# A change to a kernel

A Trainium2 kernel in Tile for eight cores. Each change is traced through the code before it is run; then its result is given, and at the end why.

## The inputs

From the reference program:

~~~python
kernel_name = 'mk_macaron_d2_jaxref_r8_f95d7f'
~~~

The reference program's inputs, by name, type and shape, before any split over the cores:

~~~text
L0_attn_x: bfloat16 [32, 256, 128]
L0_attn_Wq: bfloat16 [128, 128]
L0_attn_bq: bfloat16 [128]
L0_attn_Wd: bfloat16 [128, 32]
L0_attn_bd: bfloat16 [32]
L0_attn_Wu: bfloat16 [32, 256]
L0_attn_bu: bfloat16 [256]
L0_attn_Wo: bfloat16 [128, 128]
L0_attn_bo: bfloat16 [128]
L0_ffn_weight: bfloat16 [128, 128]
L0_ffn_aux_weight1: bfloat16 [128, 128]
L0_ffn_aux_weight2: bfloat16 [128, 128]
L0_ffn_bias: bfloat16 [128]
L1_attn_Q: bfloat16 [64, 128, 16]
L1_attn_K: bfloat16 [64, 128, 16]
L1_attn_V: bfloat16 [64, 128, 16]
L1_attn_W: bfloat16 [128, 64, 16]
L1_ffn_w_freq_real: bfloat16 [128, 128]
L1_ffn_w_freq_imag: bfloat16 [128, 128]
L1_ffn_bias: bfloat16 [128]
~~~

## The kernel

This version passes the check below.

~~~python
import numpy as np
import concourse.bass as bass
from concourse import mybir
AF = mybir.ActivationFunctionType
OP = mybir.AluOpType
BF = mybir.dt.bfloat16
F32 = mybir.dt.float32
I32 = mybir.dt.int32
PSUM = bass.MemoryType.PSUM
NB, H = 4, 16
GROUPS = [list(range(8))]
def input_shard_spec():
    return {"L0_attn_x": (("core_a", "core_b", "hbm"), None, None)}
def _consts():
    import ml_dtypes
    bf = ml_dtypes.bfloat16
    n = np.arange(128)
    ang = 2.0 * np.pi * ((n[:, None] * n[None, :]) % 128) / 128.0
    c, s = np.cos(ang), np.sin(ang)
    ident = np.eye(128)
    center = ident - 1.0 / 128.0
    onesk = np.full((128, 128), 1.0 / 128.0)
    cc, scn = c @ center, s @ center
    blk = (n[:, None] // 8 == n[None, :] // 8).astype(np.float64)
    blk16 = blk[:, ::8]
    arr = np.concatenate([ident, center, onesk, 0.5 * ident, blk, blk16, c, s, cc, scn, scn, -cc], axis=1)
    return arr.astype(np.float32).astype(bf)
class K:
    pass
def kernel(tc, ins, outs):
    nc = tc.nc
    k = K()
    out = outs[0]
    cdram = nc.inline_tensor(_consts(), name="consts")
    nc.scalar.preload_act_table_set("exp_and_others")
    with (
        tc.tile_pool(name="w", bufs=1) as wp,
        tc.tile_pool(name="act", bufs=4) as ap_,
        tc.tile_pool(name="wk", bufs=2) as wk,
        tc.tile_pool(name="pt", bufs=6) as ptp,
        tc.tile_pool(name="ps", bufs=2, space=PSUM) as ps,
    ):
        xin = ins["L0_attn_x"][:, :, :].rearrange("b (t p) d -> p (b t) d", p=128)
        x0 = wp.tile([128, 2 * NB, 128], BF, name="x0")
        nc.sync.dma_start(out=x0[:, 0:4], in_=xin[:, 0:4])
        cst = wp.tile([128, 11 * 128 + 16], BF, name="cst")
        nc.scalar.dma_start(out=cst[:, 0:656], in_=cdram[:, 0:656])
        nc.sync.dma_start(out=x0[:, 4:8], in_=xin[:, 4:8])
        ident, center, onesk, half_i, blk = (cst[:, i * 128 : (i + 1) * 128] for i in range(5))
        blkall = cst[:, 512:656]
        C, S = cst[:, 656:784], cst[:, 784:912]
        cs, sc = cst[:, 912:1168], cst[:, 1168:1424]
        def load(name, shape, src, eng):
            t = wp.tile(shape, BF, name=name)
            eng.dma_start(out=t[:], in_=src)
            return t
        def col(name, n, eng):
            return load(name + "_c", [n, 1], ins[name][:].unsqueeze(1), eng)
        def bcast(name, n, eng):
            return load(name + "_b", [128, n], ins[name][:].unsqueeze(0).to_broadcast([128, n]), eng)
        w1 = load("w1", [128, 128], ins["L0_ffn_weight"][:, :], nc.scalar)
        w2 = load("w2", [128, 128], ins["L0_ffn_aux_weight1"][:, :], nc.scalar)
        w3 = load("w3", [128, 128], ins["L0_ffn_aux_weight2"][:, :], nc.sync)
        bf_c = col("L0_ffn_bias", 128, nc.gpsimd)
        wq = load("wq", [128, 128], ins["L0_attn_Wq"][:, :], nc.sync)
        wd = load("wd", [128, 32], ins["L0_attn_Wd"][:, :], nc.scalar)
        wu = load("wu", [32, 256], ins["L0_attn_Wu"][:, :], nc.sync)
        bq_c = col("L0_attn_bq", 128, nc.gpsimd)
        bd_c = col("L0_attn_bd", 32, nc.gpsimd)
        bu = bcast("L0_attn_bu", 256, nc.gpsimd)
        wo = load("wo", [128, 128], ins["L0_attn_Wo"][:, :], nc.sync)
        bo_c = col("L0_attn_bo", 128, nc.gpsimd)
        nc.scalar.dma_start(out=cst[:, 656:1424], in_=cdram[:, 656:1424])
        wr = load("wr", [128, 128], ins["L1_ffn_w_freq_real"][:, :], nc.sync)
        wi = load("wi", [128, 128], ins["L1_ffn_w_freq_imag"][:, :], nc.sync)
        b1_c = col("L1_ffn_bias", 128, nc.gpsimd)
        b_1 = bcast("L1_ffn_bias", 128, nc.gpsimd)
        qk = wp.tile([128, 2048], BF, name="qk")
        nc.sync.dma_start(out=qk[0:64, :], in_=ins["L1_attn_Q"][:, :, :].rearrange("q d h -> q (d h)"))
        nc.sync.dma_start(out=qk[64:128, :], in_=ins["L1_attn_K"][:, :, :].rearrange("q d h -> q (d h)"))
        v2 = wp.tile([128, 2048], BF, name="v2")
        vflat = ins["L1_attn_V"][:, :, :].rearrange("q d h -> q (d h)")
        nc.sync.dma_start(out=v2[0:64, :], in_=vflat)
        nc.sync.dma_start(out=v2[64:128, 0:2047], in_=vflat[:, 1:2048])
        nc.gpsimd.memset(v2[64:128, 2047:2048], 0.0)
        wt = load("wt", [128, 1024], ins["L1_attn_W"][:, :, :].rearrange("d v h -> d (v h)"), nc.sync)
        BANK = 2048
        where = {"S": (0, 2, 2), "mm": (4, 3, 1), "t": (7, 1, 1), "w": (6, 2, 1), "q": (4, 2, 1), "z": (7, 1, 1)}
        for i in range(NB):
            where[f"c{i}"] = (i, 1, 1)
        def mmtile(name, shape=(128, 512), dt=F32, tag="mm"):
            bank0, bufs, banks = where[tag]
            t = ps.tile(
                [128, banks * BANK // (4 if dt == F32 else 2)], dt, name=name, tag=tag, offset=bank0 * BANK, bufs=bufs
            )
            if len(shape) == 2:
                return t[:, 0 : shape[1]]
            if len(shape) == 3:
                return t[:, 0 : shape[1] * shape[2]].rearrange("p (a b) -> p a b", b=shape[2])
            return t[:, 0 : shape[1] * shape[2] * shape[3]].rearrange(
                "p (a b c) -> p a b c", b=shape[2], c=shape[3]
            )
        def sb(name, shape, dt=BF):
            return wp.tile(shape, dt, name=name)
        def f32col(name, src, mul=1.0):
            t = sb(name, [128, 1], F32)
            nc.vector.tensor_scalar(t[:], src[:], mul, None, op0=OP.mult)
            return t
        def prep_ffn():
            p = mmtile("p_t", (128, 128), BF, "w")
            nc.tensor.transpose(p[:], w2[:], ident)
            w2T = sb("w2T", [128, 128])
            nc.vector.tensor_copy(w2T[:], p[:])
            pc = mmtile("p_w1T", tag="w")
            nc.tensor.matmul(pc[:, 0:128], lhsT=w1[:], rhs=center, start=True, stop=True)
            w1T = sb("w1T", [128, 128])
            nc.scalar.copy(w1T[:], pc[:, 0:128])
            p2 = mmtile("p_w23", tag="w")
            nc.tensor.matmul(p2[:, 0:128], lhsT=w2T[:], rhs=w3[:], start=True, stop=True)
            w23 = sb("w23", [128, 128])
            nc.vector.tensor_copy(w23[:], p2[:, 0:128])
            p3 = mmtile("p_w123", tag="w")
            nc.tensor.matmul(p3[:, 0:128], lhsT=w1T[:], rhs=w23[:], start=True, stop=True)
            k.wf = sb("wf", [128, 128])
            nc.vector.tensor_copy(k.wf[:], p3[:, 0:128])
            k.bf = f32col("bf", bf_c)
        def prep_attn0():
            p = mmtile("p_wdT", tag="w")
            nc.tensor.matmul(p[0:32, 0:128], lhsT=wd[:], rhs=center, start=True, stop=True)
            wdT = sb("wdT", [32, 128])
            nc.vector.tensor_copy(wdT[:], p[0:32, 0:128])
            bdb = sb("bdb", [32, 128])
            nc.vector.tensor_copy(bdb[:], bd_c[:].to_broadcast([32, 128]))
            p2 = mmtile("p_wdu", tag="w")
            nc.tensor.matmul(p2[:, 0:256], lhsT=wdT[:], rhs=wu[:], start=True, stop=True)
            nc.tensor.matmul(p2[:, 256:512], lhsT=bdb[:], rhs=wu[:], start=True, stop=True)
            k.wkv = sb("wkv", [128, 2, 16, 8])
            k.bkv = sb("bkv", [128, 2, 16, 8])
            nc.vector.tensor_copy(k.wkv[:], p2[:, 0:256].rearrange("p (h two e) -> p two h e", two=2, e=8))
            nc.vector.tensor_tensor(
                k.bkv[:].rearrange("p two h e -> p h two e"),
                p2[:, 256:512].rearrange("p (h two e) -> p h two e", two=2, e=8),
                bu[:].rearrange("p (h two e) -> p h two e", two=2, e=8),
                op=OP.add,
            )
            p3 = mmtile("p_wq", tag="w")
            nc.tensor.matmul(p3[:, 0:128], lhsT=center, rhs=wq[:], start=True, stop=True)
            k.wqc = sb("wqc", [128, 128])
            nc.scalar.copy(k.wqc[:], p3[:, 0:128])
            k.wo2 = sb("wo2", [128, 128])
            nc.vector.tensor_scalar(k.wo2[:], wo[:], 2.0, None, op0=OP.mult)
            k.bo2 = f32col("bo2", bo_c, 2.0)
            k.bq = f32col("bq", bq_c)
        def prep_fft():
            p = mmtile("p_ab", tag="w")
            nc.tensor.matmul(p[:, 0:256], lhsT=wr[:], rhs=cs, start=True, stop=False)
            nc.tensor.matmul(p[:, 0:256], lhsT=wi[:], rhs=sc, start=False, stop=True)
            ab = sb("ab", [128, 256])
            nc.scalar.copy(ab[:], p[:, 0:256])
            p2 = mmtile("p_m", tag="w")
            nc.tensor.matmul(p2[:, 0:128], lhsT=ab[:, 0:128], rhs=C, start=True, stop=False)
            nc.tensor.matmul(p2[:, 0:128], lhsT=ab[:, 128:256], rhs=S, start=False, stop=True)
            k.m1 = sb("m1", [128, 128])
            nc.vector.tensor_scalar(k.m1[:], p2[:, 0:128], 1.0 / 128.0, None, op0=OP.mult)
            k.m2 = sb("m2", [128, 128])
            nc.vector.tensor_scalar(k.m2[:], k.m1[:], 0.5, None, op0=OP.mult)
            k.b2 = sb("b2", [128, 128])
            nc.vector.tensor_scalar(k.b2[:], b_1[:], 0.5, None, op0=OP.mult)
            k.b1 = f32col("b1", b1_c)
        def prep_attn1():
            k.wqT = sb("wqT", [128, 16, 64])
            k.wkT = sb("wkT", [128, 16, 64])
            k.wvT = sb("wvT", [128, 1024])
            k.wp = sb("wpT", [128, 8, 128])
            wt2 = sb("wt2", [128, 16, 64])
            with tc.issue_after(k.at_atT):
                for g in range(4):
                    hs = slice(4 * g, 4 * g + 4)
                    nc.scalar.copy(wt2[:, hs, :], wt[:].rearrange("p (v h) -> p h v", h=16)[:, hs, :])
            qkv = qk[:].rearrange("p (d h) -> p d h", h=16)
            for g in range(2):
                p = mmtile(f"p_qk{g}", (128, 1024), BF, "w")
                for i in range(8):
                    nc.tensor.transpose(p[:, i * 128 : (i + 1) * 128], qkv[:, :, g * 8 + i], ident)
                pv = p[:].rearrange("p (i two e) -> p two i e", i=8, two=2)
                nc.vector.tensor_copy(k.wqT[:, g * 8 : g * 8 + 8, :], pv[:, 0])
                nc.vector.tensor_copy(k.wkT[:, g * 8 : g * 8 + 8, :], pv[:, 1])
                yield
            v2v = v2[:].rearrange("p (d h) -> p d h", h=16)
            p = mmtile("p_v", (128, 1024), BF, "w")
            for j in range(8):
                nc.tensor.transpose(p[:, j * 128 : (j + 1) * 128], v2v[:, :, 2 * j], ident)
            nc.vector.tensor_copy(k.wvT[:], p[:])
            yield
            p = mmtile("p_w", (128, 1024), BF, "w")
            for j in range(8):
                nc.tensor.transpose(
                    p[:, j * 128 : (j + 1) * 128], wt2[:, 2 * j : 2 * j + 2, :].rearrange("p a e -> p (a e)"), ident
                )
            nc.vector.tensor_scalar(
                k.wp[:], p[:].rearrange("p (j d) -> p j d", j=8), 0.125, None, op0=OP.mult
            )
            yield
        def newx(nm="X"):
            return ap_.tile([128, 256], BF, name=nm, bufs=2)
        def bank(name, tag, dt=F32):
            return mmtile(name, (128, 512), dt, tag)
        def norm(X, tag, exact=False):
            p = bank("p_n", tag)
            nc.tensor.matmul(p[:, 0:256], lhsT=center, rhs=X, start=True, stop=True)
            sq = wk.tile([128, 256], BF, name=f"sq_{tag}")
            nc.scalar.activation(sq[:], p[:, 0:256], AF.Square)
            if exact:
                xc = wk.tile([128, 256], BF, name=f"xc_{tag}")
                nc.scalar.copy(xc[:], p[:, 0:256])
                X = xc[:]
            yield
            for t in range(2):
                nc.tensor.matmul(
                    p[:, 256 + t : 257 + t], lhsT=sq[:, t * 128 : (t + 1) * 128], rhs=onesk[:, 0:1],
                    start=True, stop=True,
                )
            pair = tag[0] == "c"
            i = 2 * int(tag[1]) % 4 if pair else 0
            if i == 0:
                k.ve[tag] = wk.tile([128, 4], F32, name=f"ve_{tag}")
                k.rs[tag] = wk.tile([128, 4], BF, name=f"rs_{tag}")
            first = f"c{int(tag[1]) // 2 * 2}" if pair else tag
            ve, rs_t = k.ve[first], k.rs[first]
            nc.vector.tensor_scalar(ve[:, i : i + 2], p[:, 256:258], 4e-5, None, op0=OP.add)
            if not pair or i == 2:
                nc.gpsimd.tensor_tensor(rs_t[:, 0 : i + 2], ve[:, 0 : i + 2], k.mhalf[:, 0 : i + 2], op=OP.pow)
            rs = rs_t[:, i : i + 2]
            yield
            if not pair:
                yield
            for t in range(2):
                nc.tensor.matmul(
                    p[:, 256 + t * 128 : 384 + t * 128], lhsT=rs[:, t : t + 1].to_broadcast([128, 128]), rhs=ident,
                    start=True, stop=True,
                )
            xn = ap_.tile([128, 256], BF, name=f"xn3_{tag}", bufs=1) if exact else wk.tile([128, 256], BF, name=f"xn_{tag}")
            nc.vector.tensor_tensor(xn[:], X, p[:, 256:512], op=OP.mult)
            yield
            return xn
        def ffn0(X, tag):
            xn = yield from norm(X[:], tag)
            p = bank("p_f", tag)
            k.at_ffn = nc.tensor.matmul(p[:, 0:256], lhsT=k.wf[:], rhs=xn[:], start=True, stop=True).ins
            s = wk.tile([128, 256], BF, name=f"s_{tag}")
            nc.scalar.activation(s[:], p[:, 0:256], AF.Tanh, bias=k.bf[:])
            xo = newx(f"X_{tag}")
            nc.vector.tensor_tensor(xo[:], s[:], X[:], op=OP.add)
            yield
            return xo
        def ffn1(X, tag):
            xn = yield from norm(X[:], tag)
            p = bank("p_f", tag)
            nc.tensor.matmul(p[:, 0:256], lhsT=k.m1[:], rhs=xn[:], start=True, stop=True)
            xo = newx(f"X3_{tag}")
            nc.vector.scalar_tensor_tensor(xo[:], p[:, 0:256], k.b1[:], X[:], op0=OP.add, op1=OP.add)
            yield
            return xo
        def attn0(X, tag):
            xn = yield from norm(X[:], tag)
            pk = bank("pk", tag)
            pkv = pk.rearrange("p (t two e) -> p t two e", t=2, two=2)
            for t in range(2):
                o = pk[:, t * 256 : (t + 1) * 256]
                nc.tensor.matmul(o, lhsT=onesk, rhs=k.bkv[:].rearrange("p a h e -> p (a h e)"), start=True, stop=False)
                nc.tensor.matmul(
                    o, lhsT=xn[:, t * 128 : (t + 1) * 128],
                    rhs=k.wkv[:].rearrange("p a h e -> p (a h e)"), start=False, stop=True,
                )
            ke = wk.tile([128, 2, 128], BF, name=f"ke_{tag}")
            nc.scalar.activation(ke[:], pkv[:, :, 0, :], AF.Exp)
            kr = wk.tile([128, 2, 128], BF, name=f"kr_{tag}")
            nc.scalar.activation(kr[:], pkv[:, :, 0, :], AF.Relu)
            va = wk.tile([128, 2, 144], BF, name=f"va_{tag}")
            nc.gpsimd.memset(va[:, :, 128:144], 1.0)
            nc.scalar.copy(va[:, :, 0:128], pkv[:, :, 1, :])
            kf = wk.tile([128, 2, 128], BF, name=f"kf_{tag}")
            nc.vector.scalar_tensor_tensor(kf[:], ke[:], 1.0, kr[:], op0=OP.min, op1=OP.add)
            yield
            pq = bank("pq", "q")
            k.at_q = nc.tensor.matmul(pq[:, 0:256], lhsT=k.wqc[:], rhs=xn[:], start=True, stop=True).ins
            qe = wk.tile([128, 256], BF, name=f"qe_{tag}")
            nc.scalar.activation(qe[:], pq[:, 0:256], AF.Exp, bias=k.bq[:])
            qr = wk.tile([128, 256], BF, name=f"qr_{tag}")
            nc.scalar.activation(qr[:], pq[:, 0:256], AF.Relu, bias=k.bq[:])
            qf = wk.tile([128, 256], BF, name=f"qf_{tag}")
            nc.vector.scalar_tensor_tensor(qf[:], qe[:], 1.0, qr[:], op0=OP.min, op1=OP.add)
            pc = bank("pc", tag)
            for t in range(2):
                nc.tensor.matmul(pc[:, 0:144], lhsT=kf[:, t], rhs=va[:, t], start=(t == 0), stop=(t == 1))
            ctx = wk.tile([128, 144], BF, name=f"ctx_{tag}")
            nc.vector.tensor_tensor(ctx[:], pc[:, 0:144], blkall, op=OP.mult)
            yield
            po = bank("po", tag)
            for t in range(2):
                nc.tensor.matmul(
                    po[:, t * 256 : t * 256 + 144], lhsT=qf[:, t * 128 : (t + 1) * 128], rhs=ctx[:], start=True, stop=True
                )
            pov = po.rearrange("p (t e) -> p t e", t=2)
            rd = wk.tile([128, 2, 16], F32, name=f"rd_{tag}")
            nc.vector.tensor_scalar(rd[:], pov[:, :, 128:144], 1e-6, None, op0=OP.add)
            rd2 = wk.tile([128, 2, 16], F32, name=f"rd2_{tag}")
            nc.vector.reciprocal(rd2[:], rd[:])
            at = wk.tile([128, 2, 16, 8], BF, name=f"at_{tag}")
            nc.vector.tensor_tensor(
                at[:], pov[:, :, 0:128].rearrange("p t (h e) -> p t h e", e=8),
                rd2[:].unsqueeze(3).to_broadcast([128, 2, 16, 8]), op=OP.mult,
            )
            pt = bank("p_at", tag, BF)
            for t in range(2):
                nc.tensor.transpose(
                    pt[:, t * 128 : (t + 1) * 128], at[:, t].rearrange("p h e -> p (h e)"), ident
                )
            atT = wk.tile([128, 256], BF, name=f"atT_{tag}")
            k.at_atT = nc.scalar.copy(atT[:], pt[:, 0:256]).ins
            yield
            p = bank("p_o", tag)
            nc.tensor.matmul(p[:, 0:256], lhsT=k.wo2[:], rhs=atT[:], start=True, stop=True)
            xo = newx(f"X_{tag}")
            nc.vector.scalar_tensor_tensor(xo[:], p[:, 0:256], k.bo2[:], X[:], op0=OP.add, op1=OP.add)
            yield
            return xo
        def pre(b, tag):
            pT = bank("pT0", tag, BF)
            for t in range(2):
                nc.tensor.transpose(pT[:, t * 128 : (t + 1) * 128], x0[:, 2 * b + t], ident)
            X = newx(f"X_{tag}")
            nc.vector.tensor_scalar(X[:], pT[:, 0:256], 2.0, None, op0=OP.mult)
            yield
            X = yield from ffn0(X, tag)
            X = yield from attn0(X, tag)
            X = yield from ffn0(X, tag)
            X = yield from ffn1(X, tag)
            k.X3[b] = X
            k.xn3[b] = yield from norm(X[:], tag, exact=True)
        okc = wp.tile([128, NB], F32, name="okc")
        k.X3, k.xn3 = {}, {}
        def cols(d, b):
            return d[b][:]
        def proj(b):
            xT = cols(k.xn3, b)
            qT = ap_.tile([128, 8, 256], BF, name="qT", bufs=2)
            kT = ap_.tile([128, 8, 256], BF, name="kT", bufs=2)
            va = ap_.tile([128, 2, 16, 65], BF, name="vaug", bufs=3)
            k.qkv[b] = (qT, kT, va)
            nc.gpsimd.memset(va[:, :, :, 64:65], 1.0)
            for jj in range(4):
                for w, dst in ((k.wqT, qT), (k.wkT, kT)):
                    p = mmtile("p_qkp", tag="mm")
                    for i in range(2):
                        j = jj * 2 + i
                        nc.tensor.matmul(
                            p[:, i * 256 : (i + 1) * 256],
                            lhsT=w[:, 2 * j : 2 * j + 2, :].rearrange("p a e -> p (a e)"),
                            rhs=xT, start=True, stop=True,
                        )
                    o = dst[:, jj * 2 : jj * 2 + 2, :]
                    pi = p[:].rearrange("p (i n) -> p i n", i=2)
                    if w is k.wkT:
                        nc.scalar.copy(o, pi)
                    else:
                        nc.vector.tensor_copy(o, pi)
                    yield
                if jj < 2:
                    for t in range(2):
                        p = mmtile("p_vp", tag="mm")
                        nc.tensor.matmul(
                            p[:], lhsT=xT[:, t * 128 : (t + 1) * 128], rhs=k.wvT[:, jj * 512 : (jj + 1) * 512],
                            start=True, stop=True,
                        )
                        o = va[:, t, jj * 8 : jj * 8 + 8, 0:64]
                        pi = p[:].rearrange("p (h e) -> p h e", h=8)
                        if t == 0:
                            nc.scalar.copy(o, pi)
                        else:
                            nc.vector.tensor_copy(o, pi)
                        yield
        def yT_part(yT, yn, jj):
            pT = mmtile("p_yT", (128, 2, 256), BF, "mm")
            for i in range(2):
                for t in range(2):
                    j = jj * 2 + i
                    nc.tensor.transpose(
                        pT[:, i, t * 128 : (t + 1) * 128],
                        yn[:, t, 2 * j : 2 * j + 2, :].rearrange("p a e -> p (a e)"), ident,
                    )
            nc.vector.tensor_copy(yT[:, jj * 2 : jj * 2 + 2, :], pT[:])
        def zproj(b, yT, js=range(8)):
            if js[0] == 0:
                k.pz[b] = mmtile("p_z", tag="z" if len(js) < 8 else "mm")
            p = k.pz[b]
            for j in js:
                nc.tensor.matmul(
                    p[:, 0:256], lhsT=k.wp[:, j, :], rhs=yT[:, j, :], start=(j == 0), stop=(j == 7)
                )
            if js[-1] < 7:
                return None
            xo = ap_.tile([128, 256], BF, name="X4", bufs=4)
            nc.vector.tensor_tensor(xo[:], p[:, 0:256], cols(k.X3, b), op=OP.add)
            return xo
        def scores(b, j):
            qT, kT, va = k.qkv[b]
            pS = mmtile("pS", (128, 2, 512), tag="S")
            for kt in range(2):
                for a in range(2):
                    r = slice(64 * a, 64 * a + 64)
                    o = pS[:, a, 0:256] if kt == 0 else pS[:, a, 256:384]
                    nc.tensor.matmul(
                        o, lhsT=kT[r, j, kt * 128 : (kt + 1) * 128], rhs=qT[r, j, kt * 128 : 256],
                        start=True, stop=True,
                    )
            k.pS[b, j] = pS
        def weights(b, j):
            pS = k.pS.pop((b, j))
            pt = ptp.tile([128, 2, 384], BF, name="pt")
            nc.scalar.activation(pt[:], pS[:, :, 0:384], AF.Exp, scale=1.0 / 128.0)
            dv = pt[:].rearrange("p a (g e) -> p a g e", e=128)[:, :, 0:3:2, :]
            nc.gpsimd.affine_select(
                dv, dv, pattern=[[0, 2], [0, 2], [1, 128]], compare_op=OP.is_ge, fill=0.0, base=0,
                channel_multiplier=-1,
            )
            k.pt[b, j] = pt
        def values(b, j):
            qT, kT, va = k.qkv[b]
            if j == 0:
                k.yn[b] = ap_.tile([128, 2, 16, 64], BF, name="yn", bufs=2)
                k.yT[b] = ap_.tile([128, 8, 256], BF, name="yT", bufs=2)
                k.rzb[b] = ap_.tile([128, 8, 2, 2], F32, name="rzb", bufs=2)
            pt = k.pt.pop((b, j))
            py = mmtile("py", (128, 2, 2, 65))
            for a in range(2):
                h = 2 * j + a
                nc.tensor.matmul(py[:, 0, a, :], lhsT=pt[:, a, 0:128], rhs=va[:, 0, h, :], start=True, stop=True)
                nc.tensor.matmul(py[:, 1, a, :], lhsT=pt[:, a, 128:256], rhs=va[:, 0, h, :], start=True, stop=False)
                nc.tensor.matmul(py[:, 1, a, :], lhsT=pt[:, a, 256:384], rhs=va[:, 1, h, :], start=False, stop=True)
            nc.vector.reciprocal(k.rzb[b][:, j], py[:, :, :, 64])
            nc.vector.tensor_tensor(
                k.yn[b][:, :, 2 * j : 2 * j + 2, :], py[:, :, :, 0:64],
                k.rzb[b][:, j].unsqueeze(3).to_broadcast([128, 2, 2, 64]), op=OP.mult,
            )
        def check(b):
            rzf = k.rzb[b][:].rearrange("p j t a -> p (j t a)")
            le = wk.tile([128, 32], F32, name="le")
            nc.vector.tensor_scalar(le[:], rzf, 1e30, None, op0=OP.is_le)
            le2 = wk.tile([128, 32], F32, name="le2")
            nc.vector.scalar_tensor_tensor(
                le2[:], rzf, 1e-30, le[:], op0=OP.is_ge, op1=OP.mult, accum_out=okc[:, b : b + 1]
            )
        def attn1_truemax(b):
            qT, kT, va = k.qkv[b]
            yn = ap_.tile([128, 2, 16, 64], BF, name="yn", bufs=2)
            yT = ap_.tile([128, 8, 256], BF, name="yT", bufs=2)
            for h in range(H):
                j, r = h // 2, slice(64 * (h % 2), 64 * (h % 2) + 64)
                for t in range(2):
                    n = 128 * (t + 1)
                    p = mmtile("p_s")
                    nc.tensor.matmul(
                        p[:, 0:n], lhsT=qT[r, j, t * 128 : (t + 1) * 128], rhs=kT[r, j, 0:n], start=True, stop=True
                    )
                    sm = wk.tile([128, 256], F32, name="sm")
                    nc.vector.tensor_tensor(sm[:, 0:n], p[:, 0:n], causal[:, 256 - n : 256], op=OP.add)
                    mx = wk.tile([128, 1], F32, name="mx")
                    nc.vector.reduce_max(mx[:], sm[:, 0:n], axis=mybir.AxisListType.X)
                    nm = wk.tile([128, 1], F32, name="nm")
                    nc.vector.tensor_scalar(nm[:], mx[:], -1.0 / 128.0, None, op0=OP.mult)
                    e = wk.tile([128, 256], BF, name="es")
                    z = wk.tile([128, 1], F32, name="z")
                    nc.scalar.activation(e[:, 0:n], sm[:, 0:n], AF.Exp, scale=1.0 / 128.0, bias=nm[:], accum_out=z[:])
                    rz = wk.tile([128, 1], F32, name="rzs")
                    nc.vector.reciprocal(rz[:], z[:])
                    pT = mmtile("p_eT", (128, 256), BF)
                    for c in range(t + 1):
                        nc.tensor.transpose(pT[:, c * 128 : (c + 1) * 128], e[:, c * 128 : (c + 1) * 128], ident)
                    eT = wk.tile([128, 256], BF, name="eT")
                    nc.vector.tensor_copy(eT[:, 0:n], pT[:, 0:n])
                    py = mmtile("py_s", tag="mm")
                    for c in range(t + 1):
                        nc.tensor.matmul(
                            py[:, 0:64], lhsT=eT[:, c * 128 : (c + 1) * 128], rhs=va[:, c, h, 0:64],
                            start=(c == 0), stop=(c == t),
                        )
                    nc.vector.tensor_scalar(yn[:, t, h, :], py[:, 0:64], rz[:], None, op0=OP.mult)
            for jj in range(4):
                yT_part(yT, yn, jj)
            k.x4[b] = zproj(b, yT)
        ov = out[:, :, :].rearrange("(r b) (p t) d -> b p r (t d)", b=NB, t=2)
        evs = [wp.tile([128, 8, 258], BF, name=f"ev{b}") for b in range(NB)]
        def tail(b):
            x4 = k.x4[b]
            last = b == NB - 1
            xv = x4[:].rearrange("p (c t) -> p t c", t=2)
            def residual(o, t):
                nc.tensor.matmul(o, lhsT=onesk, rhs=k.b2[:], start=True, stop=False)
                nc.tensor.matmul(o, lhsT=xv[:, t], rhs=half_i, start=False, stop=False)
            gen = norm(x4[:], "t")
            if last:
                next(gen)
                po = mmtile("p_out", (128, 2, 512), tag="S")
                for t in range(2):
                    residual(po[:, t, 0:128], t)
            xn = yield from gen
            xnv = xn[:].rearrange("p (c t) -> p t c", t=2)
            if not last:
                po = mmtile("p_out", (128, 2, 128), tag="t")
            for t in range(2):
                if not last:
                    residual(po[:, t], t)
                nc.tensor.matmul(po[:, t, 0:128], lhsT=xnv[:, t], rhs=k.m2[:], start=False, stop=True)
            ob = wk.tile([128, 258], BF, name="ob")
            if last:
                nc.scalar.copy(ob[:, 0:128], po[:, 0, 0:128])
                nc.vector.tensor_copy(ob[:, 128:256], po[:, 1, 0:128])
            else:
                nc.vector.tensor_copy(ob[:, 0:256], po.rearrange("p t d -> p (t d)"))
            nc.vector.tensor_copy(ob[:, 256:258].bitcast(F32), okc[:, b : b + 1])
            yield
            ev = evs[b]
            with tc.collective(replica_groups=GROUPS, shared_outs=[ev[:]], sems=1) as cc:
                (recv,) = cc.sems
                inc = cc.remote_dma_broadcast_einops(
                    ev[:], ob[:], remote_sem=recv, repeat="R p f -> S p R f"
                )
                cc.wait_inc(recv, inc, acquire=[ev[:]])
            nc.sync.dma_start(out=ov[b][:, 0:4], in_=ev[:, 0:4, 0:256])
            nc.scalar.dma_start(out=ov[b][:, 4:8], in_=ev[:, 4:8, 0:256])
            yield
        k.pz = {}
        k.ve, k.rs = {}, {}
        k.qkv, k.x4, k.pt, k.pS, k.yn, k.yT, k.rzb = {}, {}, {}, {}, {}, {}, {}
        k.mhalf = sb("mhalf", [128, 4], F32)
        nc.gpsimd.memset(k.mhalf[:], -0.5)
        def run(*gens):
            gens = list(gens)
            while gens:
                gens = [g for g in gens if next(g, 1) is None]
        def attention():
            LAG, N = 4, 8 * NB
            projs = [proj(b) for b in range(NB)]
            tails = []
            s = 0
            while s < N + LAG + 3 or tails:
                if s < N:
                    if s % 2 == 0:
                        scores(s // 8, s % 8)
                        scores(s // 8, s % 8 + 1)
                    weights(s // 8, s % 8)
                    if s // 8 + 1 < NB:
                        for _ in range(1 + s % 2):
                            next(projs[s // 8 + 1], None)
                v = s - LAG
                if 0 <= v < N:
                    values(v // 8, v % 8)
                v = s - LAG - 1
                if 0 <= v < N and v % 2 == 1:
                    yT_part(k.yT[v // 8], k.yn[v // 8], v % 8 // 2)
                tails = [g for g in tails if next(g, 1) is None]
                v = s - LAG - 2
                if 0 <= v < N and v % 8 == 5:
                    zproj(v // 8, k.yT[v // 8], range(6))
                if 0 <= v < N and v % 8 == 7:
                    check(v // 8)
                    k.x4[v // 8] = zproj(v // 8, k.yT[v // 8], range(6, 8))
                    tails.append(tail(v // 8))
                s += 1
        prep_ffn()
        pres = [pre(b, f"c{b}") for b in range(NB)]
        def steps(m):
            for _ in range(m):
                for g in pres:
                    next(g, None)
        steps(5)
        with tc.issue_after(k.at_ffn):
            prep_attn0()
        steps(6)
        q_in = k.at_q
        with tc.issue_after(q_in):
            prep_fft()
        run(*pres)
        with tc.issue_after(q_in):
            run(prep_attn1())
        run(proj(0))
        with tc.manual_schedule(engines={mybir.EngineType.PE}):
            attention()
        okall = wp.tile([128, NB * 8], F32, name="okall")
        for b in range(NB):
            nc.vector.tensor_copy(okall[:, b * 8 : b * 8 + 8].unsqueeze(2), evs[b][:, :, 256:258].bitcast(F32))
        oks = wp.tile([128, 1], F32, name="oks")
        nc.vector.reduce_sum(oks[:], okall[:], axis=mybir.AxisListType.X)
        ones = wp.tile([128, 128], F32, name="ones")
        nc.gpsimd.memset(ones[:], 1.0)
        pf = mmtile("pf")
        nc.tensor.matmul(pf[:, 0:1], lhsT=ones[:], rhs=oks[:], start=True, stop=True)
        flag = wp.tile([128, 1], I32, name="flag")
        nc.vector.tensor_scalar(flag[:], pf[:, 0:1], 128.0 * 128.0 * 8.0 - 0.5, None, op0=OP.is_lt)
        fv = nc.values_load(flag[0:1, 0:1], min_val=0, max_val=1)
        with tc.If(fv > 0, preferred_fallthrough_block=False):
            causal = wp.tile([128, 256], F32, name="causal")
            nc.gpsimd.memset(causal[:], 0.0)
            nc.gpsimd.affine_select(
                causal[:, 128:256], causal[:, 128:256], pattern=[[-1, 128]], compare_op=OP.is_ge, fill=-1e30, base=0,
                channel_multiplier=1,
            )
            for b in range(NB):
                run(proj(b))
                attn1_truemax(b)
                run(tail(b))
~~~

## The check

Each version is built for the chip and then run in the instruction-level simulator with its race detector on. The run must end, and the outputs must be finite and agree with the reference within bounds. A version can fail by a data race, a semaphore race, a deadlock, NaN or inf, wrong values, a read of memory that it has not written, or a refusal by the build. The simulator fills memory that was never written with NaN and refuses most reads of bytes that still belong to an earlier tile. Tile gives a tile its slot at its first write; tiles of one tag take their slots in the order in which the code first writes them, while other ready work may be reordered; a deadlock over slots is found when the kernel is built.

## Change 1, to the kernel above

~~~diff
--- before.py
+++ after.py
@@ -190,7 +190,7 @@
             p = mmtile("p_v", (128, 1024), BF, "w")
             for j in range(8):
                 nc.tensor.transpose(p[:, j * 128 : (j + 1) * 128], v2v[:, :, 2 * j], ident)
-            nc.vector.tensor_copy(k.wvT[:], p[:])
+            nc.scalar.copy(k.wvT[:], p[:])
             yield
             p = mmtile("p_w", (128, 1024), BF, "w")
             for j in range(8):
@@ -375,12 +375,12 @@
                         )
                         o = va[:, t, jj * 8 : jj * 8 + 8, 0:64]
                         pi = p[:].rearrange("p (h e) -> p h e", h=8)
-                        if t == 0:
+                        if t == 0 or jj == 0:
                             nc.scalar.copy(o, pi)
                         else:
                             nc.vector.tensor_copy(o, pi)
                         yield
-        def yT_part(yT, yn, jj):
+        def yT_part(yT, yn, jj, act=False):
             pT = mmtile("p_yT", (128, 2, 256), BF, "mm")
             for i in range(2):
                 for t in range(2):
@@ -389,10 +389,13 @@
                         pT[:, i, t * 128 : (t + 1) * 128],
                         yn[:, t, 2 * j : 2 * j + 2, :].rearrange("p a e -> p (a e)"), ident,
                     )
-            nc.vector.tensor_copy(yT[:, jj * 2 : jj * 2 + 2, :], pT[:])
+            if act:
+                nc.scalar.copy(yT[:, jj * 2 : jj * 2 + 2, :], pT[:])
+            else:
+                nc.vector.tensor_copy(yT[:, jj * 2 : jj * 2 + 2, :], pT[:])
         def zproj(b, yT, js=range(8)):
             if js[0] == 0:
-                k.pz[b] = mmtile("p_z", tag="z" if len(js) < 8 else "mm")
+                k.pz[b] = mmtile("p_z", tag="mm" if len(js) == 8 else "S" if b == NB - 1 else "z")
             p = k.pz[b]
             for j in js:
                 nc.tensor.matmul(
@@ -498,7 +501,7 @@
             def residual(o, t):
                 nc.tensor.matmul(o, lhsT=onesk, rhs=k.b2[:], start=True, stop=False)
                 nc.tensor.matmul(o, lhsT=xv[:, t], rhs=half_i, start=False, stop=False)
-            gen = norm(x4[:], "t")
+            gen = norm(x4[:], "mm" if last else "t")
             if last:
                 next(gen)
                 po = mmtile("p_out", (128, 2, 512), tag="S")
@@ -540,7 +543,7 @@
             while gens:
                 gens = [g for g in gens if next(g, 1) is None]
         def attention():
-            LAG, N = 4, 8 * NB
+            LAG, N = 3, 8 * NB
             projs = [proj(b) for b in range(NB)]
             tails = []
             s = 0
@@ -558,8 +561,9 @@
                     values(v // 8, v % 8)
                 v = s - LAG - 1
                 if 0 <= v < N and v % 2 == 1:
-                    yT_part(k.yT[v // 8], k.yn[v // 8], v % 8 // 2)
-                tails = [g for g in tails if next(g, 1) is None]
+                    yT_part(k.yT[v // 8], k.yn[v // 8], v % 8 // 2, act=s >= N)
+                if s < N or s > N + LAG:
+                    tails = [g for g in tails if next(g, 1) is None]
                 v = s - LAG - 2
                 if 0 <= v < N and v % 8 == 5:
                     zproj(v // 8, k.yT[v // 8], range(6))
~~~

### Trace

1. Hunks in order.
 - `prep_attn1`: the `k.wvT` evacuation of `p_v` (tag `w`, banks 6-7, BF) moves from VectorE to ScalarE.
 - `proj`: the `jj == 0, t == 1` copy into `va` moves to ScalarE.
 - `yT_part`: new argument `act`, which picks ScalarE for the copy out of `pT` (tag `mm`, banks 4-6).
 - `zproj`: `p_z` of batch 3 takes tag `S` (banks 0-3, two slots of two banks) in place of `z` (bank 7).
 - `tail`: the last norm uses tag `mm` in place of `t` (bank 7), with new SBUF names `sq_mm`, `ve_mm`, `rs_mm`, `xn_mm`.
 - `attention`: `LAG` goes from 4 to 3, `act=s >= N` is passed, and tails step only when `s < N or s > N + LAG`.

2. `nc.scalar.copy(k.wvT[:], p[:])`: source [128,1024] BF in one 2 KiB bank, destination BF in SBUF. ScalarE may read PSUM in any dtype, as the Trainium skill's PSUM page states, and the write is to SBUF, so the narrow-write hazard does not arise. Could `issue_after(q_in)` form a cycle by ordering this copy? `k.at_q` is a matmul, and the edge applies only to instructions on its own engine, TensorE. The copy waits on its eight transposes alone.

3. `if t == 0 or jj == 0`: both `jj == 0` pieces write `va[:, t, 0:8, 0:64]`. Column 64 still belongs to the GpSimd memset, at disjoint elements. Coverage is t = 0,1 by jj = 0,1, each written once by one of the two branches.

4. `LAG = 3`, first trips. At s=0: `scores(0,0)`, `scores(0,1)`, `weights(0,0)`. At s=2: `scores(0,2)`, `scores(0,3)` need both `S` slots back, which takes `weights(0,0)` and `weights(0,1)`, issued at s=0 and s=1. At s=3, `values(0,0)` pops `pt` made at s=0. Outstanding `pt` tiles number about four, against `bufs=6`.

5. Middle trip: does `proj(b+1)` finish before its scores? Per batch `1 + s % 2` gives 4·1 + 4·2 = 12 calls; `proj` yields 8 (q and k) plus 4 (v) = 12. The last copy is emitted on the twelfth call, before s = 8(b+1). `qT` of b-1 had its last scores at s = 8b-2, before `proj(b+1)` takes the slot at 8b. `vaug` of b-1 is read until v = 8b-1, s = 8b+2, and it has three slots.

6. Bank 7 is shared by `z` and `t`. For b = 0,1: `p_z(b)` starts at s = 8b+10 and ends at 8b+12. The tail is appended there and steps from 8b+13: p_n at 13, pow at 14, bare yield at 15, xn at 16, `p_out` and `ob` at 17. The next `p_z` is at 8b+18, after the tail step that issued the `ob` copy. The same order holds as at `LAG = 4`, shifted by one.

7. Tail 2: appended at s=28, it steps at 29, 30, 31, pauses through 32-35, and resumes at 36. Its `p_n` therefore holds bank 7 across s=34, when `zproj(3, range(6))` runs (v=29, 29 % 8 = 5). Would PE, in its manual order, wait at `p_z(3)` for a release that sits behind it? With `z` it would; the new line gives `"S" if b == NB - 1`, banks 0-3, so the conflict is absent.

8. `S` at the end. The last scores are at s=30, `pS(3,6)` and `pS(3,7)`; `weights` pops them at s=30 and s=31. `p_z(3)` at s=34 takes the slot freed by the Exp of (3,6). `p_out` of tail 3 at s=37 takes the other, freed by (3,7). Neither Exp waits on anything later in PE's order. `p_z` spans s=34 to 36, and the intervening `yT_part` at s=35 writes `mm` while tail 2 at s=36 writes bank 7. Hence no `start=True` clears the bits of the open `p_z` group. The shape, `t[:, 0:512]` of a 1024-column tile, leaves `p[:, 0:256]` inside one bank.

9. `act=s >= N`: `yT_part` runs on ScalarE at s=33 (v=29, jj=2) and s=35 (v=31, jj=3). `zproj` at s=34 needs j 0..5, that is jj 0..2, present after s=33. Its j=6,7 part at s=36 needs jj=3, from s=35. The copy is [128,2,256] on both sides. Batch 3's yT gets pieces from two engines at disjoint j, and the reading matmuls depend on both.

10. `norm(x4[:], "mm" if last else "t")`: does `int(tag[1])` fail on `"m"`? Both uses sit behind `if pair`, and `pair = tag[0] == "c"` is false. `i` is 0, so `k.ve["mm"]` and `k.rs["mm"]` are created before use; the pow covers `0:2`. `bank("p_n", "mm")` is 512 F32 columns, one bank, of the same size as before. First write is at s=37, after the last `py` (s=34) and the last `p_yT` (s=35), with no further `mm` writes inside the loop. Its slot comes free by VectorE or ScalarE copies that need nothing later.

11. Does the pause lose or loop tails? Tail 3 is appended at s=36, after that trip's step. At s=37, `s > 35` holds: tail 2 does its `p_out`, then tail 3 does p_n, residual and the statistics. Tail 2's collective is at s=38, tail 3's at s=41, the same order on all cores. The loop keeps on through `or tails` and ends. Tail 2 keeps its own local `p`, `rs` and `xn` names, and tail 3 no longer touches the `t` entries.

12. The `If` branch: `zproj(b, yT)` has `len(js) == 8`, hence `mm`, and `yT_part` defaults to VectorE. `tail(3)` then uses `mm` for its norm, taking one of three slots after `p_z` is read. `pf` also takes an `mm` slot earlier and is read by the `flag` operation.

13. SBUF growth: two slots of 512 + 512 + 16 + 8 bytes before padding, about 2.2 KiB. A rough total is w 51, ap 58, wk 67 and pt 9 KiB, near 185 KiB against about 208. It fits with a wide margin.

14. Weighing: no fault was found. The riskiest new access is `p_z(3)` beside the paused tail 2 and the later `p_out`. The line `"S" if b == NB - 1 else "z"` closes it, because both `S` tiles were released by `weights` at s=30 and 31. Values are unchanged apart from which engine copies. The forecast is a pass, with residual doubt about slot ordering in the builder.

Verdict before the run: it passes the check (chance of passing: 88 in 100).

### Result

The version passed the check.

## Why change 1 passed

A near version deadlocked:

~~~text
concourse.bass_interp.DeadlockException: Deadlock detected!
Tile p_z_1750 (needed by I-1751, InstMatmult from kernel.py::401) is waiting for a slot of tag 'z' of pool 'ps' (bufs=1); live tiles on the bytes of that tag's free slots: p_n_1680.
If tiles on the same bytes must be live at the same time, give one of them other bytes, for example with offset= or a larger ring window.
Core 0, ins I-1752, InstMatmult from kernel.py::401 deadlocked waiting for instruction I-1751, InstMatmult from kernel.py::401 to start in instruction I-1752
Core 0, ins I-1753, InstMatmult from kernel.py::401 deadlocked waiting for instruction I-1752, InstMatmult from kernel.py::401 to start in instruction I-1753
[cut]
~~~

From that version to this one:

~~~diff
--- before.py
+++ after.py
@@ -191,5 +191,5 @@
             for j in range(8):
                 nc.tensor.transpose(p[:, j * 128 : (j + 1) * 128], v2v[:, :, 2 * j], ident)
-            nc.vector.tensor_copy(k.wvT[:], p[:])
+            nc.scalar.copy(k.wvT[:], p[:])
             yield
             p = mmtile("p_w", (128, 1024), BF, "w")
@@ -376,5 +376,5 @@
                         o = va[:, t, jj * 8 : jj * 8 + 8, 0:64]
                         pi = p[:].rearrange("p (h e) -> p h e", h=8)
-                        if t == 0:
+                        if t == 0 or jj == 0:
                             nc.scalar.copy(o, pi)
                         else:
@@ -396,5 +396,5 @@
         def zproj(b, yT, js=range(8)):
             if js[0] == 0:
-                k.pz[b] = mmtile("p_z", tag="z" if len(js) < 8 else "mm")
+                k.pz[b] = mmtile("p_z", tag="mm" if len(js) == 8 else "S" if b == NB - 1 else "z")
             p = k.pz[b]
             for j in js:
@@ -502,5 +502,5 @@
                 nc.tensor.matmul(o, lhsT=onesk, rhs=k.b2[:], start=True, stop=False)
                 nc.tensor.matmul(o, lhsT=xv[:, t], rhs=half_i, start=False, stop=False)
-            gen = norm(x4[:], "t")
+            gen = norm(x4[:], "mm" if last else "t")
             if last:
                 next(gen)
@@ -544,5 +544,5 @@
                 gens = [g for g in gens if next(g, 1) is None]
         def attention():
-            LAG, N = 4, 8 * NB
+            LAG, N = 3, 8 * NB
             projs = [proj(b) for b in range(NB)]
             tails = []
~~~

The most exposed place is bank 7, which tags `z` and `t` share: `"t": (7, 1, 1)` and `"z": (7, 1, 1)`. The gate `if s < N or s > N + LAG` freezes tail 2 after its `p_n` is written, so that tile stays live until the later matmuls and the read that makes `xn`.

Near version, `LAG = 4`: tail 2 is appended at s=29, writes `p_n` at s=30, and is frozen for s=32 to 36. `zproj(3, range(6))` comes at s=35 and asks for `z`. The message says `p_z_1750` waits for a slot of tag `z` while `p_n_1680` is live on those bytes. Only batch 3's `p_z` is first written while a tail is frozen, and tails 0 and 1 read their `p_n` out before the next `p_z`, so these are batch 3's `p_z` and tail 2's `p_n`. TensorE follows the written order under `manual_schedule`, so the matmuls that let `p_n` go stand behind `p_z`.

Here, with `LAG = 3`, the overlap remains: `p_n` from s=29, freeze 32 to 35, `p_z` at s=34. `LAG` alone therefore would not close it (not run). The line `"S" if b == NB - 1 else "z"` does: the last scores are at s=30, their Exps at s=30 and 31, so both `S` slots come free without anything later on TensorE. The rule comes from the code's tag offsets and the message.

On a chip. No chip run of this version is shown, and a pass in the simulator leaves that open.

The trace in hindsight. Steps 7 and 8 decided it: they found the frozen `p_n` in bank 7, asked whether PE would wait at `p_z(3)` for a release that sits behind it, and closed the question with the `S` line. The near version's message shows that conflict, and the s values recount correctly: 29, 32 to 35, 34, 36.

Step 13 is false in one figure: "about 2.2 KiB" before padding. Two slots of 512 + 512 + 16 + 8 bytes make 2,096 bytes, about 2.05 KiB; the space verdict is unchanged.

The pass settles the open doubt about slot ordering in the builder. No step rested on left-out lines.

To carry over. When a change pauses a generator that holds a PSUM tile, list every tag whose offset covers the same bank and is first written during the pause on an engine kept in written order; if the work that lets the held tile go stands behind that write, one cure is to give one of the two tiles other bytes, freed by work that does not stand behind it.
